# Seam-row convolution: matmul split into four column tiles, with a re-laid-out seam result buffer and its copies back

A Trainium2 kernel in raw Bass, reviewed for correctness before it was run.

## The reference

~~~python
import numpy as np
import jax
import jax.numpy as jnp
def _softmax(x, axis=-1):
    return jax.nn.softmax(x, axis=axis)
def _gelu(x):
    return jax.nn.gelu(x, approximate=True)
def _silu(x):
    return jax.nn.silu(x)
def _sigmoid(x):
    return jax.nn.sigmoid(x)
def _layernorm(x, axis=-1, eps=1e-5):
    m = jnp.mean(x, axis=axis, keepdims=True)
    v = jnp.var(x, axis=axis, keepdims=True)
    return (x - m) / jnp.sqrt(v + eps)
def _scatter_add(tgt, idx, src, axis=0):
    return tgt.at[idx].add(src)
def _segment_sum(src, seg, n):
    return jax.ops.segment_sum(src, seg, n)
kernel_name = 'mk_conv_preact_d2_conv_nhwc16_8150a6'
def setup_inputs(seed: int = 0):
    np.random.seed(seed)
    _w = jnp.asarray
    def _rec_inputs():
        import jax
        import jax.numpy as jnp
        _gk = jax.random.key(seed)
        x = -7.109e-05 + 0.9999 * jax.random.normal(jax.random.fold_in(_gk, 1), (64, 256, 256, 16), jnp.float32)
        return x
    x = _rec_inputs()
    def _L0_conv_setup():
        import jax, jax.numpy as jnp
        import numpy as np
        from jax import lax
        N, H, W, C = (64, 256, 256, 16)
        O, K = (16, 3)
        key = jax.random.key(seed)
        k_in, k_u, k_v, k_w = jax.random.split(key, 4)
        u = jax.random.normal(k_u, (O, K), dtype=jnp.float32) * np.sqrt(2.0 / (O + K)).astype(np.float32)
        v = jax.random.normal(k_v, (O, K), dtype=jnp.float32) * np.sqrt(2.0 / (O + K)).astype(np.float32)
        w = jax.random.normal(k_w, (O, C), dtype=jnp.float32) * np.sqrt(2.0 / (O + C)).astype(np.float32)
        b = jnp.zeros((O,), dtype=jnp.float32)
        inputs = jax.random.normal(k_in, (N, H, W, C), dtype=jnp.float32)
        return {'inputs': inputs, 'u': u, 'v': v, 'w': w, 'b': b}
    _L0_conv_all = _L0_conv_setup()
    _L0_conv_in = {k: v for k, v in _L0_conv_all.items() if k in ('u', 'v', 'w', 'b', )}
    del _L0_conv_all
    def _L1_conv_setup():
        import jax, jax.numpy as jnp
        import numpy as np
        from jax import lax
        N, H, W, C = (64, 256, 256, 16)
        O, K = (16, 3)
        key = jax.random.key(seed)
        k_in, k_u, k_v, k_w = jax.random.split(key, 4)
        u = jax.random.normal(k_u, (O, K), dtype=jnp.float32) * np.sqrt(2.0 / (O + K)).astype(np.float32)
        v = jax.random.normal(k_v, (O, K), dtype=jnp.float32) * np.sqrt(2.0 / (O + K)).astype(np.float32)
        w = jax.random.normal(k_w, (O, C), dtype=jnp.float32) * np.sqrt(2.0 / (O + C)).astype(np.float32)
        b = jnp.zeros((O,), dtype=jnp.float32)
        inputs = jax.random.normal(k_in, (N, H, W, C), dtype=jnp.float32)
        return {'inputs': inputs, 'u': u, 'v': v, 'w': w, 'b': b}
    _L1_conv_all = _L1_conv_setup()
    _L1_conv_in = {k: v for k, v in _L1_conv_all.items() if k in ('u', 'v', 'w', 'b', )}
    del _L1_conv_all
    return {
        "x": x,
        "L0_conv_u": _L0_conv_in["u"],
        "L0_conv_v": _L0_conv_in["v"],
        "L0_conv_w": _L0_conv_in["w"],
        "L0_conv_b": _L0_conv_in["b"],
        "L1_conv_u": _L1_conv_in["u"],
        "L1_conv_v": _L1_conv_in["v"],
        "L1_conv_w": _L1_conv_in["w"],
        "L1_conv_b": _L1_conv_in["b"],
    }
def reference(x, L0_conv_u, L0_conv_v, L0_conv_w, L0_conv_b, L1_conv_u, L1_conv_v, L1_conv_w, L1_conv_b):
    import jax
    import jax.numpy as jnp
    def _L0_conv_ref(inputs, u, v, w, b):
        import jax, jax.numpy as jnp
        import numpy as np
        from jax import lax
        N, H, W, C = (64, 256, 256, 16)
        O, K = (16, 3)
        kern = jnp.einsum('lj,lk,li->ijkl', u, w, v)
        out = lax.conv_general_dilated(inputs, kern, window_strides=(1, 1), padding='SAME', dimension_numbers=('NHWC', 'HWIO', 'NHWC'))
        return jax.nn.relu(out + b)
    def _L1_conv_ref(inputs, u, v, w, b):
        import jax, jax.numpy as jnp
        import numpy as np
        from jax import lax
        N, H, W, C = (64, 256, 256, 16)
        O, K = (16, 3)
        kern = jnp.einsum('lj,lk,li->ijkl', u, w, v)
        out = lax.conv_general_dilated(inputs, kern, window_strides=(1, 1), padding='SAME', dimension_numbers=('NHWC', 'HWIO', 'NHWC'))
        return jax.nn.relu(out + b)
    def _gn(v, G=8, eps=1e-5):
        B_, H_, W_, C_ = v.shape
        g = v.reshape(B_, H_, W_, G, C_ // G)
        m = jnp.mean(g, axis=(1, 2, 4), keepdims=True)
        s = jnp.var(g, axis=(1, 2, 4), keepdims=True)
        return ((g - m) / jnp.sqrt(s + eps)).reshape(v.shape)
    def _ln_c(v, eps=1e-6):
        m = jnp.mean(v, axis=-1, keepdims=True)
        s = jnp.var(v, axis=-1, keepdims=True)
        return (v - m) / jnp.sqrt(s + eps)
    def _ln_t(v, eps=1e-5):
        m = jnp.mean(v, axis=-1, keepdims=True)
        s = jnp.var(v, axis=-1, keepdims=True)
        return (v - m) / jnp.sqrt(s + eps)
    def _to_tokens(v):
        B_, H_, W_, C_ = v.shape
        return v.reshape(B_, H_ * W_, C_)
    def _from_tokens(t, like):
        return t.reshape(like.shape)
    x = x + _L0_conv_ref(_gn(x), L0_conv_u, L0_conv_v, L0_conv_w, L0_conv_b)
    x = x + _L1_conv_ref(_gn(x), L1_conv_u, L1_conv_v, L1_conv_w, L1_conv_b)
    return x
_drawn_inputs = setup_inputs
def setup_inputs(seed=0):
    import zlib
    import numpy as np
    out = dict(_drawn_inputs(seed))
    spreads = {'L0_conv_b': (0.0, 0.1), 'L1_conv_b': (0.0, 0.1)}
    factors = {}
    for name, (base, spread) in spreads.items():
        noise = np.random.default_rng([zlib.crc32(name.encode()), seed]).standard_normal(out[name].shape)
        drawn = base * np.exp(spread * noise) if base else spread * noise
        out[name] = jnp.asarray(drawn.astype(out[name].dtype))
    for name, factor in factors.items():
        out[name] = (out[name] * factor).astype(out[name].dtype)
    return out
~~~

## The kernel before

This version passed the check below.

~~~python
from contextlib import ExitStack
import numpy as np
import concourse.bass as bass
from concourse import mybir
IMAGES, H, W, C = 64, 256, 256, 16
P = 128
HALVES = H // P
GN_GROUPS = 8
EPS = 1e-5
TAPS = 3
LAYERS = 2
PX = P // C
SPAN = PX + 2
BANK = 512
BUFS = 4
JOBS = BUFS * LAYERS
GROUPS = IMAGES // BUFS
TILES_W = []
_start = 0
while _start < W:
    _windows = [s for s in range(_start, _start + 4 * PX, PX) if s < W]
    _end = _windows[-1] + PX
    TILES_W.append((_start + (_start > 0), W - 1 if _end == W else _end - 2, _windows))
    _start = W if _end == W else _end - 2
TILES = [(half, *t) for half in range(HALVES) for t in TILES_W]
NT = len(TILES)
T_SLOTS = 3
PS_T, PS_Z, PS_B = 2, 2, 3
LOAD_AT = 6
STORE_AT = 3
EARLY = 2
SEAM_AT = 9
STAT_AT, ROOT_AT = 10, 12
BANDS = list(range(C))
BANDS.insert(SEAM_AT, "seam")
NB = len(BANDS)
ADD_PX = 32
ADDS = HALVES * W // ADD_PX
STATS = HALVES * GN_GROUPS
FILL_FROM = 3
FILL_A = 24
PARAMS = C + 2 * TAPS * C + C + TAPS + 1
def on_scalar(i):
    return i % 3 == 2
ZA = sum(on_scalar(i) for i in range(NT))
ZV = NT - ZA
def z_before(i, scalar):
    return sum(on_scalar(n) == scalar for n in range(i + 1))
def layer_of(k):
    return k % 4 // 2
def buf_of(k):
    return 2 * (k // 4) + k % 2
def build(nc, x, params, shifts, spans, seams, pick, out):
    fp32 = mybir.dt.float32
    ALU = mybir.AluOpType
    ACT = mybir.ActivationFunctionType
    AX = mybir.AxisListType
    x_rows = x.rearrange("n (s p) w c -> n p s (w c)", p=P)
    out_rows = out.rearrange("n (s p) w c -> n p s (w c)", p=P)
    with ExitStack() as ctx:
        def sb(name, shape):
            return ctx.enter_context(nc.sbuf_tensor(name, shape, fp32))
        def sem(name):
            return ctx.enter_context(nc.semaphore(name))
        X = [sb(f"image{b}", [P, HALVES, W * C]) for b in range(BUFS)]
        Z = sb("z", [P, C, HALVES, W])
        R = sb("relu", [P, C, HALVES, W])
        T = sb("transposed", [P, T_SLOTS, BANK])
        band = [sb(f"band{y}", [P, C, P]) for y in range(LAYERS)]
        mix = [sb(f"mix{y}", [P, SPAN, C]) for y in range(LAYERS)]
        seam_w = [sb(f"seam_w{y}", [P, P]) for y in range(LAYERS)]
        par = [sb(f"parameters{y}", [P, PARAMS]) for y in range(LAYERS)]
        shift = sb("shift", [P, TAPS, P])
        span = sb("span", [P, TAPS, SPAN])
        pick_s = sb("pick", [P, 2, GN_GROUPS])
        ones = sb("ones", [P, P])
        seam_z = sb("seam_z", [P, W])
        seam_r = sb("seam_r", [2 * C, W])
        bn = sb("bn", [P, STATS, 2, 3])
        squares = sb("squares", [P, STATS, 2])
        sums = sb("sums", [P, 2, GN_GROUPS])
        picked = sb("picked", [P, 2, GN_GROUPS])
        moments = sb("moments", [P, 2])
        small = sb("small", [P, 6])
        norm = sb("norm", [P, 2, 2])
        seam_mask = Z[:, 0:1, :, :].rearrange("p l s w -> p (l s w)")[:, 0:TAPS * P].rearrange(
            "p (i m) -> p i m", i=TAPS)
        z_flat = Z[:, 1:1 + LAYERS, :, :].rearrange("p l s w -> p l (s w)")
        mixed = [z_flat[:, y, 0:TAPS * C].rearrange("p (j l) -> p j l", j=TAPS) for y in range(LAYERS)]
        part = [z_flat[:, y, TAPS * C:(TAPS + SPAN) * C].rearrange("p (q l) -> p q l", q=SPAN)
                for y in range(LAYERS)]
        scratch = [R[:, 4 * y:4 * y + 4, :, :].rearrange("p l s w -> p (l s w)").rearrange(
            "p (l m) -> p l m", l=C) for y in range(LAYERS)]
        ps_t = [ctx.enter_context(nc.psum_tensor(f"ps_t{i}", [P, BANK], fp32)) for i in range(PS_T)]
        ps_z = [ctx.enter_context(nc.psum_tensor(f"ps_z{i}", [P, BANK], fp32)) for i in range(PS_Z)]
        ps_b = [ctx.enter_context(nc.psum_tensor(f"ps_b{i}", [P, BANK], fp32)) for i in range(PS_B)]
        ps_s = ctx.enter_context(nc.psum_tensor("ps_s", [P, BANK], fp32))
        const_in = sem("const_in")
        image_in = [sem(f"image_in{b}") for b in range(BUFS)]
        image_out = [sem(f"image_out{b}") for b in range(BUFS)]
        ones_set = sem("ones_set")
        built = sem("built")
        set_step = sem("set_step")
        set_step_pool = sem("set_step_pool")
        turned = sem("turned")
        normed = sem("normed")
        z_made = sem("z_made")
        z_vector = sem("z_vector")
        z_scalar = sem("z_scalar")
        seam_in = sem("seam_in")
        banded = sem("banded")
        relued = sem("relued")
        seam_out = sem("seam_out")
        added = sem("added")
        stat_step = sem("stat_step")
        stat_sums = sem("stat_sums")
        rooted = sem("rooted")
        norm_set = sem("norm_set")
        def value(per_job, t, k, count):
            return t * (JOBS * per_job) + (k * per_job + count)
        def grouped(eng, group):
            group(0, True, False)
            with eng.Fori(1, GROUPS - 1) as t:
                group(t, False, False)
            group(GROUPS - 1, False, True)
        block = ctx.enter_context(nc.Block())
        def build_matrices(engine, eng, y, steps):
            wt = par[y][:, 0:C]
            u = par[y][:, C:C + TAPS * C].rearrange("p (l j) -> p j l", j=TAPS)
            v = par[y][:, C + TAPS * C:C + 2 * TAPS * C].rearrange("p (l i) -> p i l", i=TAPS)
            seam_v = par[y][:, PARAMS - 1 - TAPS:PARAMS - 1]
            done = [0]
            def step(instruction):
                done[0] += 1
                instruction.then_inc(steps, 1)
                eng.wait_ge(steps, done[0])
            for j in range(TAPS):
                step(engine.tensor_tensor(mixed[y][:, j, :], wt, u[:, j, :], ALU.mult))
            shape = [P, SPAN, C]
            for j in range(TAPS):
                to = mix[y][:, :, :] if j == 0 else part[y]
                step(engine.tensor_tensor(to, span[:, j, :].unsqueeze(2).to_broadcast(shape),
                                          mixed[y][:, j, :].unsqueeze(1).to_broadcast(shape), ALU.mult))
                if j:
                    step(engine.tensor_tensor(mix[y][:], mix[y][:], part[y], ALU.add))
            shape = [P, C, P]
            for i in range(TAPS):
                to = band[y] if i == 0 else scratch[y]
                step(engine.tensor_tensor(to[:, :, :], shift[:, i, :].unsqueeze(1).to_broadcast(shape),
                                          v[:, i, :].unsqueeze(2).to_broadcast(shape), ALU.mult))
                if i:
                    step(engine.tensor_tensor(band[y][:], band[y][:], scratch[y][:, :, :], ALU.add))
            for i in range(TAPS):
                to = seam_w[y] if i == 0 else part[y].rearrange("p q l -> p (q l)")[:, 0:P]
                step(engine.tensor_tensor(to[:, :], seam_mask[:, i, :],
                                          seam_v[:, i:i + 1].to_broadcast([P, P]), ALU.mult))
                if i:
                    step(engine.tensor_tensor(seam_w[y][:], seam_w[y][:], to[:, :], ALU.add))
            engine.tensor_copy(small_done[y], par[y][:, 0:1]).then_inc(built, 1)
        small_done = [small[:, 4 + y:5 + y] for y in range(LAYERS)]
        @block.sync
        def _(sp):
            for y in range(LAYERS):
                sp.dma_start(par[y][:], params[y]).then_inc(const_in, 16)
            sp.dma_start(shift[:], shifts).then_inc(const_in, 16)
            sp.dma_start(span[:], spans).then_inc(const_in, 16)
            sp.dma_start(seam_mask, seams).then_inc(const_in, 16)
            sp.dma_start(pick_s[:], pick).then_inc(const_in, 16)
            for b in range(BUFS):
                sp.dma_start(X[b][:], x_rows[b]).then_inc(image_in[b], 16)
            def group(t, first, last):
                for k in range(JOBS):
                    sp.wait_ge(banded, value(NB, t, k, 1))
                    for s, p in enumerate((P - 2, 0)):
                        sp.dma_start(seam_z[2 * s * C:2 * (s + 1) * C, :],
                                     Z[p:p + 2, :, s, :]).then_inc(seam_in, 16)
                    sp.wait_ge(relued, value(NB, t, k, NB))
                    for r, (p, s) in enumerate(((P - 1, 0), (0, 1))):
                        sp.dma_start(R[p:p + 1, :, s, :], seam_r[r * C:(r + 1) * C, :]).then_inc(seam_out, 16)
            grouped(sp, group)
        @block.gpsimd
        def _(pool):
            nc.gpsimd.memset(ones[:], 1.0).then_inc(ones_set, 1)
            nc.gpsimd.memset(seam_z[:], 0.0).then_inc(ones_set, 1)
            pool.wait_ge(const_in, 16 * 6)
            build_matrices(nc.gpsimd, pool, 1, set_step_pool)
        @block.tensor
        def _(pe):
            def transposes(t, k, i):
                half, _, _, windows = TILES[i]
                b = buf_of(k)
                if layer_of(k) == 0:
                    pe.wait_ge(image_in[b], (t + 1) * 16)
                else:
                    chunks = (windows[-1] + PX - 1) // ADD_PX + 1
                    pe.wait_ge(added, value(ADDS, t, k - 2 + 1 - 1, half * (ADDS // HALVES) + chunks))
                if not (isinstance(t, int) and t == 0 and k == 0 and i < PS_T):
                    pe.wait_ge(normed, value(NT, t, k, i - PS_T + 1))
                for n, s in enumerate(windows):
                    last = nc.tensor.transpose(ps_t[i % PS_T][:, n * P:(n + 1) * P],
                                               X[b][:, half, s * C:(s + PX) * C], shift[:, 1, :])
                last.then_inc(turned, 1)
            def rows_step(t, k, i):
                _, lo, hi, windows = TILES[i]
                pe.wait_ge(normed, value(NT, t, k, i + 1))
                if i >= PS_Z:
                    scalar = on_scalar(i - PS_Z)
                    pe.wait_ge(z_scalar if scalar else z_vector,
                               value(ZA if scalar else ZV, t, k, z_before(i - PS_Z, scalar)))
                for n, s in enumerate(windows):
                    a, z = max(s - 1, lo), min(s + PX, hi)
                    last = nc.tensor.matmul(
                        ps_z[i % PS_Z][:, (a - lo) * C:(z + 1 - lo) * C],
                        T[:, i % T_SLOTS, n * P:(n + 1) * P],
                        mix[layer_of(k)][:, a - s + 1:z - s + 2, :].rearrange("p q l -> p (q l)"),
                        start=(n == 0), stop=(n == len(windows) - 1), skip_group_check=True)
                last.then_inc(z_made, 1)
            def group(t, first, last):
                for k in range(JOBS):
                    y = layer_of(k)
                    for i in range(NT):
                        if i < NT - PS_T:
                            transposes(t, k, i + PS_T)
                        rows_step(t, k, i)
                        if i >= NT - PS_T and k + 1 < JOBS:
                            transposes(t, k + 1, i + PS_T - NT)
                        elif i >= NT - PS_T and not last:
                            transposes(t + 1, 0, i + PS_T - NT)
                    pe.wait_ge(z_vector, value(ZV, t, k, ZV))
                    pe.wait_ge(z_scalar, value(ZA, t, k, ZA))
                    for m, l in enumerate(BANDS):
                        if m >= PS_B:
                            pe.wait_ge(relued, value(NB, t, k, m - PS_B + 1))
                        elif not (first and k == 0):
                            pe.wait_ge(relued, value(NB, t, k, -NB + (NB - 1 - m) // PS_B * PS_B + m + 1))
                        if l == "seam":
                            pe.wait_ge(seam_in, value(2 * 16, t, k, 2 * 16))
                            nc.tensor.matmul(ps_b[m % PS_B][:, 0:W], seam_w[y][:], seam_z[:],
                                             start=True, stop=True).then_inc(banded, 1)
                        else:
                            nc.tensor.matmul(ps_b[m % PS_B][:], band[y][:, l, :],
                                             Z[:, l, :, :].rearrange("p s w -> p (s w)"),
                                             start=True, stop=True).then_inc(banded, 1)
                        if m == STAT_AT and not (last and k == JOBS - 1):
                            stat_product(t, k + 1)
            def stat_product(t, k):
                pe.wait_ge(stat_step, value(STAT_STEPS, t, k, STAT_SUMS))
                nc.tensor.matmul(ps_s[:, 0:2 * GN_GROUPS], ones[:], sums[:].rearrange("p a g -> p (a g)"),
                                 start=True, stop=True).then_inc(stat_sums, 1)
            pe.wait_ge(const_in, 16 * 6)
            pe.wait_ge(ones_set, 2)
            for i in range(PS_T):
                transposes(0, 0, i)
            stat_product(0, 0)
            pe.wait_ge(built, LAYERS)
            grouped(pe, group)
        @block.scalar
        def _(act):
            def root(t, k):
                act.wait_ge(stat_step, value(STAT_STEPS, t, k, STAT_VAR))
                nc.scalar.activation(small[:, 2:3], small[:, 1:2], ACT.Sqrt).then_inc(rooted, 1)
            def normalise(t, k, i, first):
                n = len(TILES[i][3]) * P
                if i == 0:
                    act.wait_ge(norm_set, value(1, t, k, 1))
                act.wait_ge(turned, value(NT, t, k, i + 1))
                if not (first and k == 0 and i < T_SLOTS):
                    act.wait_ge(z_made, value(NT, t, k, i - T_SLOTS + 1))
                nc.scalar.activation(T[:, i % T_SLOTS, 0:n], ps_t[i % PS_T][:, 0:n], ACT.Identity,
                                     scale=norm[:, k % 2, 0:1], bias=norm[:, k % 2, 1:2]).then_inc(normed, 1)
            def store(t, b):
                act.dma_start(out_rows[t * BUFS + b], X[b][:]).then_inc(image_out[b], 16)
            def load(t, b):
                act.wait_ge(image_out[b], (t + 1) * 16)
                act.dma_start(X[b][:], x_rows[(t + 1) * BUFS + b]).then_inc(image_in[b], 16)
            def z_out(t, k, i):
                half, lo, hi, _ = TILES[i]
                act.wait_ge(z_made, value(NT, t, k, i + 1))
                nc.scalar.activation(
                    Z[:, :, half, lo:hi + 1],
                    ps_z[i % PS_Z][:, 0:(hi + 1 - lo) * C].rearrange("p (q l) -> p l q", l=C),
                    ACT.Identity).then_inc(z_scalar, 1)
            def group(t, first, last):
                for k in range(JOBS):
                    y = layer_of(k)
                    for i in range(NT):
                        if i >= EARLY or (first and k == 0):
                            normalise(t, k, i, first)
                        if i >= 2 and on_scalar(i - 2):
                            z_out(t, k, i - 2)
                        if i == LOAD_AT and layer_of(k - 2) == 1 and not (first and k < 2) and not (
                                last and k > 1):
                            load(t - 1 if k < 2 else t, buf_of((k - 2) % JOBS))
                    for i in range(NT - 2, NT):
                        if on_scalar(i):
                            z_out(t, k, i)
                    if not (first and k == 0):
                        act.wait_ge(added, value(ADDS, t, k, 0))
                    for m, l in enumerate(BANDS):
                        act.wait_ge(banded, value(NB, t, k, m + 1))
                        if l == "seam":
                            nc.scalar.activation(seam_r[:], ps_b[m % PS_B][0:2 * C, 0:W], ACT.Relu,
                                                 bias=par[y][0:2 * C, PARAMS - 1:PARAMS]).then_inc(relued, 1)
                        else:
                            at = C + 2 * TAPS * C + l
                            nc.scalar.activation(R[:, l, :, :].rearrange("p s w -> p (s w)"),
                                                 ps_b[m % PS_B][:], ACT.Relu,
                                                 bias=par[y][:, at:at + 1]).then_inc(relued, 1)
                        if m == STORE_AT and layer_of(k - 1) == 1 and not (first and k == 0):
                            store(t - 1 if k == 0 else t, buf_of((k - 1) % JOBS))
                        if m == ROOT_AT and not (last and k == JOBS - 1):
                            root(t, k + 1)
                        if m >= NB - 1 - EARLY and m < NB - 1 and not (last and k == JOBS - 1):
                            normalise(t, k + 1, m - (NB - 1 - EARLY), False)
            act.wait_ge(const_in, 16 * 6)
            root(0, 0)
            grouped(act, group)
            act.wait_ge(added, IMAGES * LAYERS * ADDS)
            store(GROUPS - 1, BUFS - 1)
            for b in range(BUFS):
                act.wait_ge(image_out[b], GROUPS * 16)
        @block.vector
        def _(dve):
            def z_out(t, k, i):
                half, lo, hi, _ = TILES[i]
                dve.wait_ge(z_made, value(NT, t, k, i + 1))
                nc.vector.tensor_copy(
                    Z[:, :, half, lo:hi + 1],
                    ps_z[i % PS_Z][:, 0:(hi + 1 - lo) * C].rearrange("p (q l) -> p l q", l=C),
                ).then_inc(z_vector, 1)
            def add(t, k, c):
                s, w0 = c // (ADDS // HALVES), c % (ADDS // HALVES) * ADD_PX
                if c == 0:
                    dve.wait_ge(seam_out, value(2 * 16, t, k, 2 * 16))
                x_ch = X[buf_of(k % JOBS)][:, s, w0 * C:(w0 + ADD_PX) * C].rearrange("p (w c) -> p c w", c=C)
                nc.vector.tensor_tensor(x_ch, x_ch, R[:, :, s, w0:w0 + ADD_PX], ALU.add).then_inc(added, 1)
            def stat(t, k, n):
                if n == 0:
                    if layer_of(k) == 0:
                        dve.wait_ge(image_in[buf_of(k % JOBS)], (t + k // JOBS + 1) * 16)
                    else:
                        dve.wait_ge(added, value(ADDS, t, k - 1, 0))
                g, s = n % GN_GROUPS, n // GN_GROUPS
                pair = X[buf_of(k % JOBS)][:, s, :].rearrange("p (w c) -> p w c", c=C)[:, :, 2 * g:2 * g + 2]
                return nc.vector.bn_stats(bn[:, n, :, :].rearrange("p a b -> p (a b)"), pair)
            def norm_of(t, k, last_stat):
                done = [0]
                def step(instruction):
                    done[0] += 1
                    instruction.then_inc(stat_step, 1)
                    dve.wait_ge(stat_step, value(STAT_STEPS, t, k, done[0]))
                per = float(P * HALVES * W * 2 // (P * HALVES * 2))
                means, m2s = bn[:, :, :, 1], bn[:, :, :, 2]
                step(last_stat)
                step(nc.vector.tensor_tensor(squares[:], means, means, ALU.mult))
                step(nc.vector.scalar_tensor_tensor(out=squares[:], in0=squares[:], scalar=per, in1=m2s,
                                                    op0=ALU.mult, op1=ALU.add))
                step(nc.vector.tensor_reduce(sums[:, 0, :], bn[:, :, :, 1].rearrange(
                    "p (s g) a -> p g s a", s=HALVES), AX.XY, ALU.add))
                step(nc.vector.tensor_reduce(sums[:, 1, :], squares[:].rearrange(
                    "p (s g) a -> p g s a", s=HALVES), AX.XY, ALU.add))
                assert done[0] == STAT_SUMS
                dve.wait_ge(stat_sums, value(1, t, k, 1))
                step(nc.vector.tensor_tensor(picked[:].rearrange("p a g -> p (a g)"), ps_s[:, 0:2 * GN_GROUPS],
                                             pick_s[:].rearrange("p a g -> p (a g)"), ALU.mult))
                step(nc.vector.tensor_reduce(moments[:], picked[:], AX.X, ALU.add))
                mean, square = moments[:, 0:1], moments[:, 1:2]
                step(nc.vector.tensor_tensor(small[:, 0:1], mean, mean, ALU.mult))
                step(nc.vector.tensor_scalar(small[:, 3:4], square, small[:, 0:1], EPS,
                                             ALU.subtract, ALU.add))
                step(nc.vector.reciprocal(small[:, 1:2], small[:, 3:4]))
                assert done[0] == STAT_VAR
                dve.wait_ge(rooted, value(1, t, k, 1))
                scale, bias = norm[:, k % 2, 0:1], norm[:, k % 2, 1:2]
                step(nc.vector.tensor_scalar(small[:, 0:1], small[:, 2:3], small[:, 2:3], small[:, 3:4],
                                             ALU.mult, ALU.mult))
                step(nc.vector.tensor_scalar(small[:, 0:1], small[:, 0:1], -0.5, 1.5, ALU.mult, ALU.add))
                step(nc.vector.tensor_tensor(scale, small[:, 0:1], small[:, 2:3], ALU.mult))
                nc.vector.tensor_scalar(bias, mean, scale, -1.0, ALU.mult, ALU.mult).then_inc(norm_set, 1)
                assert done[0] == STAT_STEPS
            def group(t, first, last):
                for k in range(JOBS):
                    fill = []
                    if not (first and k == 0):
                        fill += [("add", c) for c in range(ADDS)]
                    if not (last and k == JOBS - 1):
                        fill += [("stat", n) for n in range(STATS)]
                    early = min(FILL_A, len(fill) - 1)
                    def do(count):
                        for what, n in fill[:count]:
                            if what == "add":
                                add(t, k - 1, n)
                            else:
                                ins = stat(t, k + 1, n)
                                if n == STATS - 1:
                                    norm_of(t, k + 1, ins)
                        del fill[:count]
                    for i in range(NT):
                        if not on_scalar(i):
                            z_out(t, k, i)
                        if i >= FILL_FROM:
                            do(early * (i + 1 - FILL_FROM) // (NT - FILL_FROM)
                               - early * (i - FILL_FROM) // (NT - FILL_FROM))
                    do(len(fill))
            dve.wait_ge(const_in, 16 * 6)
            for n in range(STATS):
                ins = stat(0, 0, n)
            norm_of(0, 0, ins)
            build_matrices(nc.vector, dve, 0, set_step)
            grouped(dve, group)
            for c in range(ADDS):
                add(GROUPS - 1, JOBS - 1, c)
STAT_SUMS, STAT_VAR, STAT_STEPS = 5, 10, 13
def constants():
    row, col = np.arange(P)[:, None], np.arange(P)[None, :]
    shifts = np.stack([row == col + i - 1 for i in range(TAPS)], 1).astype(np.float32)
    px, slot = np.arange(P)[:, None] // C, np.arange(SPAN)[None, :]
    spans = np.stack([px - slot + 2 == j for j in range(TAPS)], 1).astype(np.float32)
    same = (row % C == col % C) & (row < 4 * C) & (col < 2 * C)
    seams = np.stack([same & (row // C - col // C == i) for i in range(TAPS)], 1).astype(np.float32)
    group = (np.arange(P) % C // (C // GN_GROUPS))[:, None] == np.arange(GN_GROUPS)[None, :]
    pick = np.stack([group / (P * HALVES * 2), group / (P * HALVES * 2 * W)], 1).astype(np.float32)
    return {"shifts": shifts, "spans": spans, "seams": seams, "pick": pick}
def layer_params(u, v, w, b):
    def row(a):
        return np.tile(a.reshape(1, -1), (P, 1))
    return np.concatenate([np.tile(w.T, (PX, 1)), row(u), row(v), row(b),
                           np.tile(v, (P // C, 1)), np.tile(b[:, None], (P // C, 1))], axis=1)
def kernel(x, L0_conv_u, L0_conv_v, L0_conv_w, L0_conv_b, L1_conv_u, L1_conv_v, L1_conv_w, L1_conv_b):
    import concourse.bacc as bacc
    from concourse.bass_utils import run_bass_kernel_spmd
    layers = [[np.asarray(a) for a in q] for q in (
        (L0_conv_u, L0_conv_v, L0_conv_w, L0_conv_b), (L1_conv_u, L1_conv_v, L1_conv_w, L1_conv_b))]
    arrays = {"x": np.ascontiguousarray(x),
              "params": np.ascontiguousarray(np.stack([layer_params(*q) for q in layers])), **constants()}
    nc = bacc.Bacc("TRN2", target_bir_lowering=False, num_devices=1, dynamic_dma_scratch_size=1024)
    aps = {n: nc.dram_tensor("in_" + n, a.shape, mybir.dt.from_np(a.dtype), kind="ExternalInput").ap()
           for n, a in arrays.items()}
    out = nc.dram_tensor("out", (IMAGES, H, W, C), mybir.dt.float32, kind="ExternalOutput").ap()
    build(nc, aps["x"], aps["params"], aps["shifts"], aps["spans"], aps["seams"], aps["pick"], out)
    result = run_bass_kernel_spmd(nc, [{"in_" + n: a for n, a in arrays.items()}], core_ids=[0])
    return result.results[0]["out"]
~~~

## The change

The two output rows at the boundary between image halves need one small product with 64 contraction rows and 32 output rows. The change cuts the 256 columns into four pieces and places each product on its own 32-partition strip of the PSUM bank. One ScalarE Relu then covers 128 partitions by 64 columns instead of 32 by 256. The scatter of the seam rows into `R` becomes eight small DMAs, and the add waits for the larger count.

~~~diff
--- before.py
+++ after.py
@@ -39,8 +39,10 @@
 STATS = HALVES * GN_GROUPS
 FILL_FROM = 3
 FILL_A = 24
 PARAMS = C + 2 * TAPS * C + C + TAPS + 1
+SEAM_PARTS = 4
+SEAM_W = W // SEAM_PARTS
 def on_scalar(i):
     return i % 3 == 2
 ZA = sum(on_scalar(i) for i in range(NT))
 ZV = NT - ZA
@@ -74,9 +76,9 @@
         span = sb("span", [P, TAPS, SPAN])
         pick_s = sb("pick", [P, 2, GN_GROUPS])
         ones = sb("ones", [P, P])
         seam_z = sb("seam_z", [P, W])
-        seam_r = sb("seam_r", [2 * C, W])
+        seam_r = sb("seam_r", [SEAM_PARTS * 2 * C, SEAM_W])
         bn = sb("bn", [P, STATS, 2, 3])
         squares = sb("squares", [P, STATS, 2])
         sums = sb("sums", [P, 2, GN_GROUPS])
         picked = sb("picked", [P, 2, GN_GROUPS])
@@ -175,9 +177,11 @@
                         sp.dma_start(seam_z[2 * s * C:2 * (s + 1) * C, :],
                                      Z[p:p + 2, :, s, :]).then_inc(seam_in, 16)
                     sp.wait_ge(relued, value(NB, t, k, NB))
                     for r, (p, s) in enumerate(((P - 1, 0), (0, 1))):
-                        sp.dma_start(R[p:p + 1, :, s, :], seam_r[r * C:(r + 1) * C, :]).then_inc(seam_out, 16)
+                        for q in range(SEAM_PARTS):
+                            sp.dma_start(R[p:p + 1, :, s, q * SEAM_W:(q + 1) * SEAM_W],
+                                         seam_r[(2 * q + r) * C:(2 * q + r + 1) * C, :]).then_inc(seam_out, 16)
             grouped(sp, group)
         @block.gpsimd
         def _(pool):
             nc.gpsimd.memset(ones[:], 1.0).then_inc(ones_set, 1)
@@ -234,10 +238,15 @@
                         elif not (first and k == 0):
                             pe.wait_ge(relued, value(NB, t, k, -NB + (NB - 1 - m) // PS_B * PS_B + m + 1))
                         if l == "seam":
                             pe.wait_ge(seam_in, value(2 * 16, t, k, 2 * 16))
-                            nc.tensor.matmul(ps_b[m % PS_B][:, 0:W], seam_w[y][:], seam_z[:],
-                                             start=True, stop=True).then_inc(banded, 1)
+                            pe.wait_ge(const_in, 16 * 6)
+                            for q in range(SEAM_PARTS):
+                                last = nc.tensor.matmul(ps_b[m % PS_B][2 * C * q:2 * C * (q + 1), 0:SEAM_W],
+                                                        seam_w[y][0:4 * C, 0:2 * C],
+                                                        seam_z[0:4 * C, q * SEAM_W:(q + 1) * SEAM_W],
+                                                        start=True, stop=True)
+                            last.then_inc(banded, 1)
                         else:
                             nc.tensor.matmul(ps_b[m % PS_B][:], band[y][:, l, :],
                                              Z[:, l, :, :].rearrange("p s w -> p (s w)"),
                                              start=True, stop=True).then_inc(banded, 1)
@@ -298,10 +307,10 @@
                         act.wait_ge(added, value(ADDS, t, k, 0))
                     for m, l in enumerate(BANDS):
                         act.wait_ge(banded, value(NB, t, k, m + 1))
                         if l == "seam":
-                            nc.scalar.activation(seam_r[:], ps_b[m % PS_B][0:2 * C, 0:W], ACT.Relu,
-                                                 bias=par[y][0:2 * C, PARAMS - 1:PARAMS]).then_inc(relued, 1)
+                            nc.scalar.activation(seam_r[:], ps_b[m % PS_B][0:SEAM_PARTS * 2 * C, 0:SEAM_W], ACT.Relu,
+                                                 bias=par[y][0:SEAM_PARTS * 2 * C, PARAMS - 1:PARAMS]).then_inc(relued, 1)
                         else:
                             at = C + 2 * TAPS * C + l
                             nc.scalar.activation(R[:, l, :, :].rearrange("p s w -> p (s w)"),
                                                  ps_b[m % PS_B][:], ACT.Relu,
@@ -330,9 +339,9 @@
                 ).then_inc(z_vector, 1)
             def add(t, k, c):
                 s, w0 = c // (ADDS // HALVES), c % (ADDS // HALVES) * ADD_PX
                 if c == 0:
-                    dve.wait_ge(seam_out, value(2 * 16, t, k, 2 * 16))
+                    dve.wait_ge(seam_out, value(2 * SEAM_PARTS * 16, t, k, 2 * SEAM_PARTS * 16))
                 x_ch = X[buf_of(k % JOBS)][:, s, w0 * C:(w0 + ADD_PX) * C].rearrange("p (w c) -> p c w", c=C)
                 nc.vector.tensor_tensor(x_ch, x_ch, R[:, :, s, w0:w0 + ADD_PX], ALU.add).then_inc(added, 1)
             def stat(t, k, n):
                 if n == 0:
~~~

## The check

The check is the build for the chip, then a run in the instruction-level simulator with its race detector on. The run must end, and the outputs must be finite and agree with the reference within bounds. The ways it can end:

A. it passes
B. a data race: two accesses to the same memory (SBUF, PSUM or DRAM) that nothing orders, a PSUM bank conflict among them
C. a semaphore race: a wait that different increments can meet, or an increment or clear that is not ordered with a wait and can change what the wait sees
D. deadlock or hang: instructions wait on each other for ever, whether the build finds the cycle, the simulator stops, or the run times out
E. NaN or inf turns up in an output or on the way
F. wrong values: finite, but they differ from the reference by more than the check allows
G. a read of memory that was never written or still holds another tile's data, or an access out of bounds
H. the build refuses the kernel: no space, an operand or instruction that the hardware rules do not allow, or a check of the builder such as low-precision accumulation
I. the chip stops the program with an error

## The review, before the run

**Shapes and layout.** `seams` is nonzero only for `row < 4 * C` and `col < 2 * C`, so `seam_w[y][0:4 * C, 0:2 * C]` keeps every weight. `seam_z` partitions 0..63 are exactly those that the two `seam_in` DMAs fill. Piece q writes PSUM partitions 32q..32q+31, columns 0..63.

Partition 32q + 16r + l holds channel l of seam row r for columns 64q..64q+63. The copy reads `seam_r[(2 * q + r) * C:(2 * q + r + 1) * C, :]`, which starts at 32q + 16r, and writes `q * SEAM_W`. These agree. The bias column is `np.tile(b[:, None], (P // C, 1))`, so partition p holds b[p % 16] on all 128 partitions.

**PSUM.** The Relu reads `[0:128, 0:64]`, and the four products write all of it. Each has `start=True`. The Trainium skill's PSUM page says that such a matmul clears bits per bank and written quadrant. The four pieces lie in four quadrants, so none disturbs another. The bank is free because PE waits for `relued` at `m - PS_B + 1`. At m = 12 the bank's next writer waits for the seam's own Relu.

**One increment for four matmuls.** Only `last.then_inc(banded, 1)` signals. TensorE matmuls complete in program order, and `transposes` and `rows_step` already rely on this. `banded` still rises by 17 per job, so `value(NB, ...)` holds everywhere.

**seam_out.** Eight DMAs of 16 give 128 per job. The wait is `value(2 * SEAM_PARTS * 16, t, k, 2 * SEAM_PARTS * 16)`, which is 128(8t + k) + 128. Every DMA must finish to reach it, because the next job's copies cannot be issued until that job's 17 Relus finish. The final value is 128 jobs × 128 = 16384, against 4096 before. No limit on a semaphore value appears in the code, so a small doubt stays.

**seam_r reuse.** ACT rewrites it in job k only after `act.wait_ge(added, value(ADDS, t, k, 0))`. Those adds waited for the whole `seam_out` count of job k-1.

**R writes.** The copies start after `relued` reaches NB, so they follow the band Relus on the same rows. The four q pieces are disjoint but interleaved in memory. The unordered DVE and ACT writes of `Z` in `z_out` have the same interleaving and already passed the race detector.

**seam_z reuse.** The next job's loads wait for that job's first `banded`, which PE reaches after the previous seam product.

**The extra wait.** `pe.wait_ge(const_in, 16 * 6)` waits for 96. Six DMAs gave 96 before PE entered its loop, and nothing adds or clears later. It is redundant and cannot block.

**Space and initialisation.** `seam_r` shrinks from 1 KiB to 256 B per partition. Every byte read from it is written by the Relu. The `seam_z` rows above 63 are simply no longer read.

**Numerics.** The dropped contraction rows held zeros, so the sums are unchanged.

**Least trusted place.** This is the matmul whose output is `ps_b[m % PS_B][2 * C * q:2 * C * (q + 1), 0:SEAM_W]`. It is an fp32 product with a 64-row by 32-column tile, and the tile position comes only from operand starts. At q = 3 the output starts at partition 96. The skill's TensorE page allows starts at 0, 32, 64 and 96 and reports a measured 4×4 packing, so the form is legal for the array. The kernel used no column tiles before, so nothing in it proves that the builder accepts start 96 without an explicit position, or fp32 in this form. A refusal there would be the first failure.

Chances: A 66%, B 5%, C 2%, D 2%, E 1%, F 4%, G 2%, H 17%, I 1%.

Forecast: A.

## The result

The version deadlocked.

~~~text
DeadlockException: Deadlock detected!
simulate(): machine quiescent with 17 timeline(s) still parked — deadlock:
  core 0 I-11355: parked on SemWait { wait: SyncWait { sync_type: semaphore, id: 124, ant_name: Some("stat_sums"), wait_mode: sem_ge_imm, wait_value: Some(9), wait_reg: None }, receive_overhead_ns: 7 }
  core 0 I-11357: parked on DeviceAcquire { device: Engine { engine: DVE, component: WAIT_STAGE }, role: OTHER, parts: DeviceParts { mask: 65535, mode: 0 } }
  core 0 I-11359: parked on DeviceAcquire { device: Engine { engine: DVE, component: WAIT_STAGE }, role: OTHER, parts: DeviceParts { mask: 65535, mode: 0 } }
  core 0 I-11361: parked on DeviceAcquire { device: Engine { engine: DVE, component: WAIT_STAGE }, role: OTHER, parts: DeviceParts { mask: 65535, mode: 0 } }
  core 0 I-11363: parked on DeviceAcquire { device: Engine { engine: DVE, component: WAIT_STAGE }, role: OTHER, parts: DeviceParts { mask: 65535, mode: 0 } }
  core 0 I-11365: parked on DeviceAcquire { device: Engine { engine: DVE, component: WAIT_STAGE }, role: OTHER, parts: DeviceParts { mask: 65535, mode: 0 } }
  core 0 I-13198: parked on SemWait { wait: SyncWait { sync_type: semaphore, id: 96, ant_name: Some("barrier_Pool_Activation_PE_DVE_SP_gather"), wait_mode: sem_ge_imm, wait_value: Some(4), wait_reg: None }, receive_overhead_ns: 8 }
  core 0 I-150: parked on SemWait { wait: SyncWait { sync_type: semaphore, id: 120, ant_name: Some("relued"), wait_mode: sem_ge_imm, wait_value: Some(136), wait_reg: None }, receive_overhead_ns: 0 }
  core 0 I-2424: parked on DeviceAcquire { device: Engine { engine: PE, component: WAIT_STAGE }, role: OTHER, parts: DeviceParts { mask: 65535, mode: 0 } }
  core 0 I-2424: parked on SemWait { wait: SyncWait { sync_type: semaphore, id: 120, ant_name: Some("relued"), wait_mode: sem_ge_imm, wait_value: Some(133), wait_reg: None }, receive_overhead_ns: 29 }
  core 0 I-2426: parked on DeviceAcquire { device: Engine { engine: PE, component: WAIT_STAGE }, role: OTHER, parts: DeviceParts { mask: 65535, mode: 0 } }
  core 0 I-8241: parked on SemWait { wait: SyncWait { sync_type: semaphore, id: 123, ant_name: Some("stat_step"), wait_mode: sem_ge_imm, wait_value: Some(114), wait_reg: None }, receive_overhead_ns: 8 }
  core 0 I-8243: parked on DeviceAcquire { device: Engine { engine: Activation, component: WAIT_STAGE }, role: OTHER, parts: DeviceParts { mask: 65535, mode: 0 } }
  core 0 I-8245: parked on DeviceAcquire { device: Engine { engine: Activation, component: WAIT_STAGE }, role: OTHER, parts: DeviceParts { mask: 65535, mode: 0 } }
[cut]
~~~

## The repair

A later version passed the same check. Against the failing version:

~~~diff
--- before.py
+++ after.py
@@ -121,10 +121,8 @@
         def value(per_job, t, k, count):
             return t * (JOBS * per_job) + (k * per_job + count)
         def grouped(eng, group):
-            group(0, True, False)
-            with eng.Fori(1, GROUPS - 1) as t:
-                group(t, False, False)
-            group(GROUPS - 1, False, True)
+            for t in range(GROUPS):
+                group(t, t == 0, t == GROUPS - 1)
         block = ctx.enter_context(nc.Block())
         def build_matrices(engine, eng, y, steps):
             wt = par[y][:, 0:C]
@@ -239,13 +237,12 @@
                             pe.wait_ge(relued, value(NB, t, k, -NB + (NB - 1 - m) // PS_B * PS_B + m + 1))
                         if l == "seam":
                             pe.wait_ge(seam_in, value(2 * 16, t, k, 2 * 16))
-                            pe.wait_ge(const_in, 16 * 6)
                             for q in range(SEAM_PARTS):
-                                last = nc.tensor.matmul(ps_b[m % PS_B][2 * C * q:2 * C * (q + 1), 0:SEAM_W],
+                                part_done = nc.tensor.matmul(ps_b[m % PS_B][2 * C * q:2 * C * (q + 1), 0:SEAM_W],
                                                         seam_w[y][0:4 * C, 0:2 * C],
                                                         seam_z[0:4 * C, q * SEAM_W:(q + 1) * SEAM_W],
                                                         start=True, stop=True)
-                            last.then_inc(banded, 1)
+                            part_done.then_inc(banded, 1)
                         else:
                             nc.tensor.matmul(ps_b[m % PS_B][:], band[y][:, l, :],
                                              Z[:, l, :, :].rearrange("p s w -> p (s w)"),
~~~

## Which parts matter

Each of these was run through the same check:

- only the part of the repair at lines 124 to 127 (from `group(0, True, False)`) of the failing version: deadlocked, as before
- the repair without its part at lines 124 to 127 (from `group(0, True, False)`) of the failing version: passed the check

## Why

**The fault is a name.** PE's `def group(t, first, last):` takes `last` as the flag for the final group. The changed seam branch, in the body of that same function, writes `last = nc.tensor.matmul(...)`. From the first job's seam (m = 9) until that call of `group` returns, `last` holds an instruction. The run fits that object counting as true. PE then builds the rest of every group as if it were the final one.

Two tests read the flag afterwards:

- `if m == STAT_AT and not (last and k == JOBS - 1):` sits at m = 10. At k = 7 it is now false, so `stat_product(t, k + 1)` is not emitted.
- `elif i >= NT - PS_T and not last:` is also false at k = 7, so the two `transposes(t + 1, 0, ...)` are not emitted.

ACT and DVE have their own `last` flags, which are intact. They still wait for the missing work.

**The arithmetic, in group 0.** `stat_sums` rises once before `grouped`, and once in each of jobs 0 to 6, which gives 8. The message then follows engine by engine:

- DVE, in job 7's fill, reaches `norm_of(0, 8)`. It has passed its first five steps, so `stat_step` is 8 × 13 + 5 = 109. It then waits for `value(1, 0, 8, 1)` = 9 on `stat_sums`.
- ACT, in job 7 after the Relu at m = 12, calls `root(0, 8)`. It waits for `stat_step` at 8 × 13 + 10 = 114, which only DVE's later steps can supply. `relued` stands at 119 + 13 = 132.
- PE, in job 7 at m = 16, waits for `relued` at 119 + 14 = 133, which is ACT's Relu at m = 13.
- SP waits for `relued` at 7 × 17 + 17 = 136.

In PE's code the missing product belonged at m = 10, before the m = 16 wait. The next `stat_product` that PE does have is in the following group, behind that wait. So DVE waits on PE, PE on ACT and ACT on DVE.

The skipped transposes would have stalled the run next. ACT's early `normalise` at m = 14 needs `turned` at 8 × 18 + 1 = 145, and jobs 0 to 7 supply 144. That stall was never reached (not run alone).

**What cures it.** Assigning to `part_done` leaves the parameter alone, so both tests work again and the missing instructions are emitted. This is a cure, because the wait counts were right all along.

Replacing the `Fori` with a Python loop is unrelated. Alone it still deadlocked, and the repair without it passed. The printed waits on the kernel's own semaphores also belong to group 0, which was unrolled already.

Dropping `pe.wait_ge(const_in, 16 * 6)` was in the passing run together with the rename, so the runs do not separate the two. The code does: PE waits for the same 96 before `grouped`, and nothing lowers the semaphore. The rename alone is the smallest repair (not run).

The `last` inside `transposes` and `rows_step` is harmless, since each is a local of its own function.

## On a chip

Yes: the product and the transposes are missing from PE's program, so a chip would hang on the same semaphore waits. This rests on the code and on the Trainium skill's page on debugging hangs, which lists unsatisfiable semaphore waits as a cause of kernel hangs.

## The review in hindsight

The step that passed over the fault is "One increment for four matmuls"; what it says of completion order and of `banded` is right. It quotes `last.then_inc(banded, 1)` and takes comfort in "`transposes` and `rows_step` already rely on this". It checked completion order and the count of `banded`. It did not ask whether `last` was a free name in the new place, as it is in those two helpers. The seam branch sits directly in `group(t, first, last)`, and the line `if m == STAT_AT and not (last and k == JOBS - 1):` stands a few lines below the assignment.

The review recounted `banded`, `seam_out` and `const_in`, which the change names, but not `stat_sums` or `turned`, which it does not. Counting `stat_product` calls from the start through k = 7 of group 0, with `last` as the seam branch leaves it, would have given 8 against DVE's 9 before any run.

The place named as least trusted was the very statement at fault, but for its column tile and fp32 operands. Those operands are unchanged in the version that passed. Deadlock was given 2%.

## What to carry to other kernels

When a change adds an assignment inside a function that generates a kernel, compare the new name with the parameters and flags of that function and look for reads of them that run later, including lines higher in a loop body that the next iteration reaches. A name that is safe in a nested helper may be a control flag one level up. A rebound flag can silently drop instructions from one engine's program, so recount every semaphore incremented under a test of that flag, including those that the change does not mention.
